# A change to a kernel

A Trainium2 kernel in raw Bass. Each change is traced through the code before it is run; then its result is given, and at the end why.

## The inputs

The reference program's inputs, by name, type and shape:

~~~text
x: float32 [2, 1024, 256]
ctx_1024: float32 [2, 154, 256]
fside_Bx16xSxS2_0: float32 [2, 16, 1024, 154]
mask_Bx16xSxS2_bk1: bool [2, 16, 1024, 154]
L0_attn_W_to: float32 [128, 256]
L0_attn_log_decay: float32 [64]
L0_attn_frequencies: float32 [64]
L0_attn_W_from: float32 [256, 128]
L0_attn_ln1_g: float32 [256]
L0_attn_ln1_b: float32 [256]
L0_attn_ln3_g: float32 [256]
L0_attn_ln3_b: float32 [256]
L0_attn_W_ffn1: float32 [1024, 256]
L0_attn_b_ffn1: float32 [1024]
L0_attn_W_ffn2: float32 [256, 1024]
L0_attn_b_ffn2: float32 [256]
L0_xattn_Wq: float32 [256, 256]
L0_xattn_bq: float32 [256]
L0_xattn_Wk: float32 [256, 256]
L0_xattn_bk: float32 [256]
L0_xattn_Wv: float32 [256, 256]
L0_xattn_bv: float32 [256]
L0_xattn_Wo: float32 [256, 256]
L0_xattn_bo: float32 [256]
L0_ffn_w1: float32 [1024, 256]
L0_ffn_conv_w: float32 [1024, 1, 3]
L0_ffn_conv_b: float32 [1024]
L0_ffn_w2: float32 [256, 1024]
L1_attn_Q: float32 [64, 256, 16]
L1_attn_K: float32 [64, 256, 16]
L1_attn_V: float32 [64, 256, 16]
L1_attn_W: float32 [256, 64, 16]
L1_xattn_q_weights: float32 [256, 16, 64]
L1_xattn_k_weights: float32 [256, 16, 64]
L1_xattn_v_weights: float32 [256, 16, 64]
L1_xattn_g_weights: float32 [256, 16, 64]
L1_xattn_g_bias: float32 [16, 64]
L1_xattn_o_weights: float32 [16, 64, 256]
L1_xattn_o_bias: float32 [256]
L1_ffn_w_gate: float32 [768, 256]
L1_ffn_w_up: float32 [768, 256]
L1_ffn_w_down: float32 [256, 768]
~~~

## The kernel

This version passes the check below. Parts that the changes do not touch are left out, as marked.

~~~python
from contextlib import ExitStack
import numpy as np
import concourse.bass as bass
from concourse import mybir
F32 = mybir.dt.float32
F32R = mybir.dt.float32r
BF16 = mybir.dt.bfloat16
U8 = mybir.dt.uint8
I16 = mybir.dt.int16
U16 = mybir.dt.uint16
ALU = mybir.AluOpType
ACT = mybir.ActivationFunctionType
AX = mybir.AxisListType
P = 128
B, S, D = 2, 1024, 256
N = B * S
NT = N // P
# ... lines 18 to 24 left out
EC = 8
# ... lines 26 to 33 left out
class Signals:
    def __init__(self, nc, ctx):
        self.nc, self.ctx, self.made = nc, ctx, {}
    def __call__(self, name):
        if name not in self.made:
            self.made[name] = self.ctx.enter_context(self.nc.semaphore(name.replace(".", "_")))
# ... lines 40 to 43 left out
    def wait_ge(self, name, value):
        if value > self.met.get(name, 0):
            self.met[name] = value
            self.eng.wait_ge(self.sem(name), value)
# ... lines 48 to 50 left out
    def add(self, *steps):
        for step in steps:
            kind = step[0]
            self.count[kind] = self.count.get(kind, 0) + 1
            self.number[step] = self.count[kind]
            self.steps.append(step)
# ... lines 57 to 155 left out
        bank, name, value = turn_room(k, L, T)
# ... lines 157 to 204 left out
        bank, half = turn_room(k, L, T)[0], net_half(L, T)
# ... lines 206 to 217 left out
def flips_tensor(e, w, k):
    sem = k.sem
    def flip(n):
        kind, srcs, dst, bank, by = k.flips[n]
# ... lines 222 to 226 left out
        if kind == "context":
            w.wait_ge("load.context", 32)
            w.wait_ge("ln.put", NT)
# ... lines 230 to 233 left out
        if kind == "w1i":
            w.wait_ge("identb", 1)
            w.wait_ge("tern.clip", 1)
            w.wait_ge("x.kept", len(k.ahead))
        if kind == "w2i":
            w.wait_ge("tern.clip", 2)
        if kind in ("qk", "v"):
            w.wait_ge("load." + kind, 32 if kind == "qk" else 16)
            w.wait_ge("t1.hb", EC * NT // 4)
            w.wait_ge("t1.tap", vector_chunk(NT // 4, 0))
            w.wait_ge("t1.xqT", NT // 2)
# ... lines 245 to 254 left out
        idn = k.identb if kind in ("w1i", "w2i") else k.ident
# ... lines 256 to 260 left out
    kind, srcs, dst, bank, by = k.flips[n]
    bank = k.room.get(("flip", n), (bank,))[0]
    return k.PS[:, bank, :] if srcs[0].dtype == F32 else k.PS[:, bank, :].bitcast(BF16), srcs[0].shape[0], srcs[0].shape[1]
def flip_source(k, n):
    kind, srcs, dst, bank, by = k.flips[n]
# ... lines 266 to 289 left out
def opening_tiles(k, sb, sc):
# ... lines 291 to 306 left out
    k.wj = sb("wj", [P, EC * D], scope=sc)
# ... lines 308 to 313 left out
    k.wr = [sb("t1", [P, EC * D], scope=sc), sb("t2", [P, DC * EC * P], scope=sc)]
    k.wi = [sb("t1i", [P, EC * D], BF16, scope=sc), sb("t2i", [P, DC * EC * P], BF16, scope=sc)]
def opening_order(k):
# ... lines 317 to 319 left out
    o.add(("open",), ("warm", 0))
    ahead, behind = [[(kind, 0, T0 + lane) for lane in range(LANES)] for T0 in (0, BT) for kind in ("stats",)]
    o.add(*ahead, *[("aggr", 0, T) for *_, T in ahead])
    for (*_, T), (*_, U) in zip(ahead, behind):
        o.add(("unit", 0, T), ("stats", 0, U), ("aggr", 0, U), ("turn", 0, T), ("warm", 1 + T), ("put", 0, T))
    for *_, U in behind:
        o.add(("unit", 0, U), ("turn", 0, U), ("warm", 1 + U), ("put", 0, U))
    o.add(("flip", 0), ("flip", 1), ("parameters",), ("coefficients",), ("spectrum", 0))
    o.meet()
def opening_sync(e, w, k):
    sem, a = k.sem, k.a
    def open_():
# ... lines 332 to 344 left out
        e.dma_start(k.wr[0][:, :].rearrange("p (c d) -> p c d", c=EC), a["L0_ffn_w1"].rearrange("(c p) d -> p c d", p=P)).then_inc(sem("load.ternary"), 16)
# ... lines 346 to 377 left out
def opening_vector(e, w, k):
    sem = k.sem
    def open_():
        w.wait_ge("zeroed", 2)
        e.tensor_copy(k.identb[:, :], k.ident[:, :]).then_inc(sem("identb"), 1)
# ... lines 383 to 441 left out
def opening_tensor(e, w, k):
    sem, at = k.sem, k.order.at
    def warm(n):
        w.wait_ge("zeroed", 2)
        w.wait_ge("blank", 1)
        blank = k.x0P["Wq"][:, 0, :]
        if n == 0:
            for _ in range(8):
                e.matmul(k.PS[:, 0, :], k.ident[:, :], blank, start=True, stop=True)
            return
        w.wait_ge("identb", 1)
        for _ in range(2):
            e.matmul(k.PS[:, 0, :], k.identb[:, :], blank.bitcast(BF16)[:, 0:512], start=True, stop=True)
# ... lines 455 to 463 left out
    return {"spectrum": spectrum, "warm": warm}
LAST = "ueueessnsunsnussnnnusuueununuennnnnssssssussusuueuuuut"
def recurrence_order(k):
# ... lines 467 to 485 left out
    k.x0flipped = sum(by == "scalar" for *_, by in k.flips)
    v = k.wi[0][:, :].rearrange("p (c d) -> p c d", c=EC)
# ... lines 488 to 491 left out
    for n, j in enumerate(range(0, EC, 2)):
        k.flip_of("w2i", [v[:, c, q * P:(q + 1) * P] for q in (j, j + 1) for c in range(DC)],
                  k.w2i[:, j:j + 2, :].rearrange("p q d -> p (q d)"), 6 + n % 2, "scalar")
    third = list(range(second[-1] + 1, len(k.flips)))
    k.flipped = sum(by == "scalar" for *_, by in k.flips)
# ... lines 497 to 542 left out
    needs["taps", 0] = [("put", 2, NT - 1)]
# ... lines 544 to 564 left out
GAPS = dict(value=26.5, piece=33.5, f0=3.5, f0l=8, sum1=14, shift1=6.5, turn1=4.5, up0=4.5, up=5.5, down0=6.5, down1=2, sum2=8.5, sum2l=17, shift2=6, turn2=16.5,
            turn2l=5, score=11, score1=2, top=18, top3=0.5, peak=7, mix=23, spread=11.5, normal=16.5, inv=0, back=0, out=3, sum3=18, shift3=33, r3=4.5)
# ... lines 567 to 585 left out
def network_chain(t):
# ... lines 587 to 591 left out
        for kind, wait in (*(beside if aside(L, t) else alone), ("put", 0)):
# ... lines 593 to 597 left out
    yield from norm(1, g["sum1"], g["shift1"], 0 if late else g["turn1"])
# ... lines 599 to 603 left out
def recurrence_vector(e, w, k):
    sem, at = k.sem, k.order.at
    def tern_scale():
        w.wait_ge("aside", 1)
        e.tensor_scalar(k.wsc[:, 2:4], k.PS[:, 0, 0:2], 1.0 / (D * EC * P), 1e-5, ALU.mult, ALU.max).then_inc(sem("tern.factor"), 1)
# ... lines 609 to 774 left out
def near_sums(T):
    g = GAPS
    yield g["mix"], ("n.mix", T)
    yield g["spread"], ("n.spread", T)
# ... lines 779 to 785 left out
        for kind, wait in (("sum", g["sum3"]), ("mean", 0), ("square", 0), ("root", 0), ("shift", g["shift3"]), ("side", 0)):
            yield wait, (kind, 3, T)
    else:
        for kind, wait in (("r", g["r3"]), ("stats", 0), ("aggr", 0), ("unit", 0)):
            yield wait, (kind, 3, T)
def near_tensor(e, w, k):
    sem, at, PS = k.sem, k.order.at, k.PS
# ... lines 793 to 805 left out
    def query(T):
# ... lines 807 to 810 left out
        for m in range(4):
            for c in range(DC):
                y = e.matmul(PS[:, 2 + n % 2, m * P:(m + 1) * P], k.x0P["Wq"][:, c, m * P:(m + 1) * P], k.XT[:, c, T * P:(T + 1) * P],
                             start=m == 0 and c == 0, stop=c == DC - 1, skip_group_check=True)
        y.then_inc(sem("n.query"), 1)
    def score(T, part):
# ... lines 817 to 823 left out
        for m in range(3) if part == 0 else (3,):
            for j in range(4):
                if part:
                    w.wait_ge("n.max", 16 * (n - 1) + 3 * (j + 1))
                y = e.matmul(PS[:, 4 + j, m % 3 * S2:(m % 3 + 1) * S2], k.nqT[32 * j:32 * j + 32, n % 2, m, :], k.nkT[32 * j:32 * j + 32, m, b, 0:S2],
                             start=True, stop=True, skip_group_check=True)
        y.then_inc(sem("n.score"), 1)
    def peak(T):
        n = at("n.query", T)
        w.wait_ge("n.max", 16 * n)
        for m in range(4):
            y = e.matmul(PS[:, 2 + n % 2, m * P:(m + 1) * P], k.nnm[:, m, :, :].rearrange("p j v -> p (j v)"), k.ident[:, :], start=False, stop=True, skip_group_check=True)
        y.then_inc(sem("n.peak"), 1)
    def turned(T):
        n, b = at("n.query", T), T // BT
        w.wait_ge("n.q", 2 * n)
        for m in range(4):
            for j in range(4):
                y = e.matmul(PS[:, 4 + j, m * P:(m + 1) * P], k.nkT[32 * j:32 * j + 32, m, b, 0:P], k.nqT[32 * j:32 * j + 32, n % 2, m, :],
                             start=True, stop=True, skip_group_check=True)
        y.then_inc(sem("n.turned"), 1)
        for m in range(4):
            for j in range(4):
                y = e.matmul(PS[32 * j:32 * j + 32, 2 + n % 2, m * P:(m + 1) * P], k.nkT[32 * j:32 * j + 32, m, b, P:P + 32], k.nqT[32 * j:32 * j + 32, n % 2, m, :],
                             start=True, stop=True, skip_group_check=True)
        y.then_inc(sem("n.turned"), 1)
    def mix(T):
# ... lines 851 to 854 left out
        for m in range(4):
            for j in range(4):
                e.matmul(PS[32 * j:32 * j + 32, 2 + n % 2, m * P:(m + 1) * P], k.nV[b][:, 4 * m + j, :], k.nPT[:, j, m * P:(m + 1) * P], start=m == 0, stop=False, skip_group_check=True)
        for m in range(4):
            y = e.matmul(PS[:, 2 + n % 2, m * P:(m + 1) * P], k.nVt[b][:, m, :, :].rearrange("p j v -> p (j v)"), k.nPt[:, m * P:(m + 1) * P],
                         start=False, stop=True, skip_group_check=True)
        y.then_inc(sem("n.mix"), 1)
    def spread(T):
# ... lines 863 to 866 left out
        y.then_inc(sem("n.spread"), 1)
# ... lines 868 to 882 left out
    return {"n.key": key, "n.value": value, "n.query": query, "n.score": score, "n.peak": peak, "n.turned": turned, "n.mix": mix, "n.spread": spread, "n.back": back, "n.out": out}
def near_scalar(e, w, k):
    sem, at, PS = k.sem, k.order.at, k.PS
# ... lines 886 to 891 left out
            y = e.activation(k.nqT[:, n % 2, m, :], PS[:, 2 + n % 2, m * P:(m + 1) * P], ACT.Identity, bias=k.x0qs[:, m:m + 1])
        y.then_inc(sem("n.q"), 1)
    def query(T):
        n = at("n.query", T)
        w.wait_ge("n.query", n)
        w.wait_ge("n.turned", 2 * (n - 2))
        queries(n)
    def peak(T):
        n = at("n.query", T)
        w.wait_ge("n.score", 2 * n)
        w.wait_ge("n.peak", n)
        queries(n)
    def turned(T):
        n = at("n.query", T)
        w.wait_ge("n.mix", n - 1)
        w.wait_ge("n.turned", 2 * n - 1)
        for j in range(4):
            e.activation(k.nPT[:, j, :], PS[:, 4 + j, :], ACT.Exp).then_inc(sem("n.exp"), 1)
        w.wait_ge("n.turned", 2 * n)
        e.activation(k.nPt[:, :], PS[:, 2 + n % 2, :], ACT.Exp).then_inc(sem("n.exp"), 1)
    def mix(T):
        n = at("n.query", T)
        w.wait_ge("n.mix", n)
        w.wait_ge("n.spread", n - 1)
        e.copy(k.nyS[:, :, :].rearrange("p m q -> p (m q)"), PS[:, 2 + n % 2, :]).then_inc(sem("n.yS"), 1)
    def back(T):
        n = at("n.query", T)
        w.wait_ge("n.back", n)
        w.wait_ge("n.out", n - 1)
        e.copy(k.nyT[:, :, :].rearrange("p c q -> p (c q)"), PS[:, 2 + n % 2, 0:D]).then_inc(sem("n.yT"), 1)
    return {"n.key": key, "n.query": query, "n.peak": peak, "n.turned": turned, "n.mix": mix, "n.back": back}
def near_vector(e, w, k):
    sem, at, PS = k.sem, k.order.at, k.PS
    def piece(b, i):
        w.wait_ge("n.value", b + 1)
        w.wait_ge("zero", 2)
        heads = lambda x: x.rearrange("p (h v) -> p h v", v=16)
        bv = heads(k.x0bv[:, :])
        if i == 0:
            e.tensor_tensor(k.nV[b][:, :, 0:16], heads(PS[:, 4 + b, 0:D]), bv, ALU.add)
            return
        j = i - 1
        y = e.tensor_tensor(k.nVt[b][32 * j:32 * j + KT, :, j, 0:16], heads(PS[0:KT, 4 + b, D:2 * D])[:, j:H:4, :], bv[0:KT, j:H:4, :], ALU.add)
        if i == 4:
            y.then_inc(sem("value.done"), 1)
    def top(T, i):
        n = at("n.query", T)
        m, j = (i % 3, i // 3) if i < 12 else (3, i - 12)
        w.wait_ge("n.peak", n - 1)
        w.wait_ge("n.score", 2 * n - (i < 12))
        e.tensor_reduce(k.nnm[:, m, j, 0:1], PS[:, 4 + j, m % 3 * S2:(m % 3 + 1) * S2], AX.X, ALU.max, negate=True).then_inc(sem("n.max"), 1)
    def inverse(T):
        n = at("n.query", T)
        w.wait_ge("n.spread", n)
        w.wait_ge("n.back", n - 1)
        e.reciprocal(k.nrl[:, :], PS[:, 2 + n % 2, :].rearrange("p (h v) -> p h v", v=32)[:, :, 16]).then_inc(sem("n.rl"), 1)
    def normal(T):
        n = at("n.query", T)
        own = PS[:, 2 + n % 2, :].rearrange("p (h v) -> p h v", v=32)
        w.wait_ge("n.rl", n)
        e.tensor_tensor(k.ny[:, :].rearrange("p (h v) -> p h v", v=16), own[:, :, 0:16], bass.AP(k.nrl, 0, [[H, P], [1, H], [0, 16]]), ALU.mult).then_inc(sem("n.y"), 1)
    def r(L, T):
        n = at("n.query", T)
        w.wait_ge("n.out", n)
        if aside(3, T - 1):
            w.wait_ge("ln.side", at("side", 3, T - 1))
        e.tensor_tensor(k.r4[:, lane_of(3, T), :], PS[:, 2 + n % 2, D:2 * D], k.xt(T), ALU.add).then_inc(sem("ln.r"), 1)
    return {"n.piece": piece, "n.top": top, "n.inverse": inverse, "n.normal": normal, "r3": r}
def ternary_tiles(k, sb, sc):
    k.hb = sb("hb", [P, B, EC, S + 2], scope=sc)
    k.cw = sb("cw", [P, EC, 4], scope=sc)
    k.s1 = sb("s1", [P, 2, 4, 4], scope=sc)
    k.s2 = sb("s2", [P, 2, 4, 4], scope=sc)
    k.tqT = sb("tqT", [P, 2, DC, 512], scope=sc)
    k.cv = sb("cv", [P, RING, 512], scope=sc)
    k.cd = sb("cd", [P, 2, 3, P], scope=sc)
    k.hs = sb("hs", [P, 2, 512, EC], scope=sc)
    k.mxt = sb("mxt", [P, 512], scope=sc)
    k.dg = sb("dg", [P, 4, P], scope=sc)
    k.rsb = sb("rsb", [P, 512], scope=sc)
# ... lines 972 to 977 stand in the diff
    return EC * 3 // 4 * u + j - j // 4
def chunk_of(n):
    u, r = divmod(n, EC * 3 // 4)
    return u, r + r // 3
def conv_slot(u, j):
    return EC * (u // 2 * 2 + 1) + j + 1 + (5 if u == 3 else u % 2 if by_tensor(j) else 0)
def ternary_begin():
    yield 0, ("taps", 0)
    yield 1, ("t1.steps", 0)
    for kind in ("t1.scale", "t1.round"):
        for T in range(4):
            yield 0 if T else 1, (kind, T)
    yield 1, ("t1.turn", 0, 0)
    yield 0, ("t1.turn", 0, 1)
def ternary_order(k):
    o = k.order
    blocks = NT // 4
    slots = {}
    def put(n, *steps):
        slots.setdefault(n, []).extend(steps)
    k.raw = [x[0:64, :] for x in (k.hb[:, 0, :, :].rearrange("p j s -> p (j s)")[:, 0:D * H], k.hb[:, 0, :, :].rearrange("p j s -> p (j s)")[:, D * H:2 * D * H],
                                  k.hb[:, 1, :, :].rearrange("p j s -> p (j s)")[:, 0:D * H])]
    n0 = len(k.flips)
    for m in range(3):
        v = k.raw[m].rearrange("q (d h) -> q h d", h=H)
        for c in range(DC):
            for hf in range(2):
                k.flip_of(("qk", "qk", "v")[m], [v[:, hf * 8 + q, c * P:(c + 1) * P] for q in range(8)], (m, c, hf), len(k.flips) % 3, "scalar")
    o.add(("taps", 1), ("t2.diagonals",))
    for u in range(blocks):
        for j in range(EC):
            put(conv_slot(u, j) + 1, ("t2.silu", u, j))
    for u in range(blocks):
        for j in range(EC):
            put(EC * u + j, ("t1.mm", u, j))
    for u in range(blocks):
        for j in range(EC):
            put(conv_slot(u, j), ("t2.conv", u, j))
    for u in range(blocks):
        n, across = ((18, 19), (19, 22), (34, 35), (39, 40))[u]
        put(n, ("t2.max", u))
        put(across, ("t2.across", u))
        put(across + 1, ("t2.steps", u), ("t2.diag", u))
        put(across + 2, ("t2.spread", u))
        for i, T in enumerate(range(4 * u, 4 * u + 4)):
            m = across + 3 + u % 2 - u // 3 + i
            put(m, ("t2.scale", T), ("t2.round", T))
            put(m + 1, ("t2.mm", T))
            put(m + 2, ("r", 4, T), ("stats", 4, T), ("aggr", 4, T))
            put(m + 3, ("unit", 4, T))
            put(m + 4, ("turn", 4, T), ("put", 4, T))
    for u in range(1, blocks):
        n = EC * (u - 1)
        put(n, ("t1.steps", u))
        for i, T in enumerate(range(4 * u, 4 * u + 4)):
            put(n + 1 + i, ("t1.scale", T))
            put(n + 2 + i, ("t1.round", T))
        put(n + 4, ("t1.turn", u, 0))
        put(n + 6, ("t1.turn", u, 1))
    n = EC * blocks + 2
    put(EC * 2 + 3, ("causal_load", 0))
    put(EC * 4 + 3, ("causal_load", 1))
    for i in range(12):
        put(n + 4 + (i // 2 if i < 8 else i // 2 + 1), ("flip", n0 + i))
    for kind, m in (("cq", 8), ("ck", 11), ("cv", 13)):
# ... lines 1043 to 1048 stand in the diff
    k.room["cv", 0, 0] = (7, "c.k", 1)
    k.first = {kind: sum(k.flips[x[1]][4] == "scalar" for x in o.steps if x[0] == "flip" and x[1] < n0 + 4 * i + 4) for i, kind in enumerate(("cq", "ck", "cv"))}
    convs = [x[1:] for x in o.steps if x[0] == "t2.conv"]
    k.conv_pe = [x for x in convs if by_tensor(x[1])]
    k.conv_dve = [x for x in convs if not by_tensor(x[1])]
    for T in range(NT):
        k.room["turn", 4, T] = (6, "ln.put", o.at("put", 4, T) - 1)
def ternary_vector(e, w, k):
    sem, at, PS = k.sem, k.order.at, k.PS
    def small(name, u, s, src, weight):
        e.tensor_reduce(s[:, 0, :], src, AX.X, ALU.max, apply_absolute_value=True).then_inc(sem(name), 1)
        w.wait_ge(name, 5 * u + 1)
        e.tensor_scalar(s[:, 0, :], s[:, 0, :], 1e-5, None, ALU.max).then_inc(sem(name), 1)
        w.wait_ge(name, 5 * u + 2)
        e.reciprocal(s[:, 1, :], s[:, 0, :]).then_inc(sem(name), 1)
        e.tensor_scalar(s[:, 3, :], s[:, 0, :], weight, 1.0 / 127.0, ALU.mult, ALU.mult).then_inc(sem(name), 1)
        w.wait_ge(name, 5 * u + 3)
        e.tensor_scalar(s[:, 2, :], s[:, 1, :], 127.0, None, ALU.mult).then_inc(sem(name), 1)
    def steps1(u):
        if u == 0:
            w.wait_ge("rec.out", BT)
        for T in range(4 * u, 4 * u + 4):
            if aside(3, T):
                w.wait_ge("ln.side", at("side", 3, T))
            else:
                w.wait_ge("ln.unit", at("unit", 3, T))
        small("t1.small", u, k.s1[:, u % 2, :, :], k.X[:, 4 * u * D:4 * (u + 1) * D].rearrange("p (t d) -> p t d", t=4), k.wsc[:, 2:3])
    def round1(T):
        w.wait_ge("t1.scale", T + 1)
        e.tensor_scalar(k.xs4[:, T % 4, :], k.xs4[:, T % 4, :], MAGIC, k.s1[:, T // 4 % 2, 3, T % 4:T % 4 + 1], ALU.subtract, ALU.mult).then_inc(sem("t1.round"), 1)
    def diagonals():
        w.wait_ge("load.ternary", 64)
        for q in range(2):
            for n in range(3):
                y = e.tensor_scalar(k.cd[:, q, n, :], k.ident[:, :], k.cw[:, 4 * q + 3, n:n + 1], None, ALU.mult)
        y.then_inc(sem("t2.diagonals"), 1)
    def conv(u, j):
        if by_tensor(j):
            return
        n = vector_chunk(u, j)
        y = k.cv[:, n % RING, :]
        w.wait_ge("zero", 3 + u // 2)
        w.wait_ge("t1.tap", n + 1)
        e.scalar_tensor_tensor(y, tap(k, u, j, 0), k.cw[:, j, 0:1], y, ALU.mult, ALU.add).then_inc(sem("t2.taps"), 1)
        w.wait_ge("t2.taps", 2 * k.conv_dve.index((u, j)) + 1)
        if u % 2 == 0:
            w.wait_ge("t1.hb", EC * (u + 1) + j + 1)
        e.scalar_tensor_tensor(y, tap(k, u, j, 2), k.cw[:, j, 2:3], y, ALU.mult, ALU.add).then_inc(sem("t2.taps"), 1)
    def most(u):
        w.wait_ge("t2.silu", at("t2.silu", u, EC - 1))
        w.wait_ge("t2.across", u)
        e.tensor_reduce(k.mxt[:, :], k.hs[:, u % 2, :, :], AX.X, ALU.max, apply_absolute_value=True).then_inc(sem("t2.max"), 1)
    def steps2(u):
        w.wait_ge("t2.across", u + 1)
        small("t2.small", u, k.s2[:, u % 2, :, :], PS[:, 3, :].rearrange("p (t q) -> p t q", t=4), k.wsc[:, 3:4])
    def diag(u):
        w.wait_ge("t2.small", 5 * (u + 1))
        w.wait_ge("t2.spread", u)
        inverse = bass.AP(k.s2, (u % 2 * 4 + 2) * 4, [[32, P], [1, 4], [0, P]])
        e.tensor_tensor(k.dg[:, :, :], bass.AP(k.ident, 0, [[P, P], [0, 4], [1, P]]), inverse, ALU.mult).then_inc(sem("t2.diag"), 1)
    def scale2(T):
        u, q = T // 4, T % 4
        w.wait_ge("t2.rsb", u + 1)
        w.wait_ge("t2.round", T - 1)
        e.tensor_tensor(k.hm_[:, T % 2, :, :], k.hs[:, u % 2, q * P:(q + 1) * P, :], bass.AP(k.rsb, q * P, [[512, P], [1, P], [0, EC]]), ALU.mult).then_inc(sem("t2.scale"), 1)
    def round2(T):
        w.wait_ge("t2.scale", T + 1)
        w.wait_ge("t2.mm", T - 1)
        e.tensor_scalar(k.hq[:, T % 2, :, :], k.hm_[:, T % 2, :, :], MAGIC, MAGIC, ALU.add, ALU.subtract).then_inc(sem("t2.round"), 1)
    def r(L, T):
        w.wait_ge("t2.mm", T + 1)
        e.scalar_tensor_tensor(k.r4[:, T % 2, :], PS[:, 4 + T % 2, 0:D], k.s2[:, T // 4 % 2, 3, T % 4:T % 4 + 1], k.xt(T), ALU.mult, ALU.add).then_inc(sem("ln.r"), 1)
    return {"t1.steps": steps1, "t1.round": round1, "t2.diagonals": diagonals, "t2.conv": conv, "t2.max": most, "t2.steps": steps2, "t2.diag": diag, "t2.scale": scale2, "t2.round": round2, "r4": r}
def tap(k, u, j, n):
    return k.hb[:, u // 2, j, u % 2 * 512 + n:u % 2 * 512 + n + 512]
def ternary_tensor(e, w, k):
    sem, at, PS = k.sem, k.order.at, k.PS
    def turn1(u, hf):
        w.wait_ge("t1.round", 4 * u + 2 * hf + 2)
        w.wait_ge("t1.xqT", at("t1.turn", u, hf) - 1)
        if u:
            w.wait_ge("ln.r", at("r", 3, NT - 1))
        for c in range(DC):
            for q in range(2):
                m = e.transpose(PS[:, 2 if u else 1, (2 * c + q) * P:(2 * c + q + 1) * P], k.xs4[:, 2 * hf + q, c * P:(c + 1) * P], k.ident[:, :])
        m.then_inc(sem("t1.turn"), 1)
    def mm1(u, j):
        n = EC * u + j + 1
        w.wait_ge("t1.xqT", 2 * u + 2)
        if n > 2:
            w.wait_ge("t1.hb", n - 2)
            before = divmod(n - 3, EC)
            if not by_tensor(before[1]):
                w.wait_ge("t1.tap", vector_chunk(*before) + 1)
        for c in range(DC):
            m = e.matmul(PS[:, n % 2, :], k.w1f[:, c, j * P:(j + 1) * P], k.tqT[:, u % 2, c, :], start=c == 0, stop=c == DC - 1)
        m.then_inc(sem("t1.mm"), 1)
    def conv(u, j):
        if not by_tensor(j):
            return
        w.wait_ge("zero", 3 + u // 2)
        w.wait_ge("t2.diagonals", 1)
        w.wait_ge("t1.hb", EC * (u + (u + 1) % 2) + j + 1)
        n = k.conv_pe.index((u, j))
        if n:
            w.wait_ge("t2.silu", at("t2.silu", *k.conv_pe[n - 1]))
        for n in range(3):
            m = e.matmul(PS[:, 7, :], k.cd[:, j // 4, n, :], tap(k, u, j, n), start=n == 0, stop=n == 2)
        m.then_inc(sem("t2.conv"), 1)
    def across(u):
        w.wait_ge("t2.max", u + 1)
        w.wait_ge("t2.rsb", u)
        for q in range(4):
            m = e.transpose(PS[:, 3, q * P:(q + 1) * P], k.mxt[:, q * P:(q + 1) * P], k.ident[:, :])
        m.then_inc(sem("t2.across"), 1)
# ... lines 1164 to 1169 stand in the diff
            w.wait_ge("ln.r", at("r", 4, T - 2))
# ... lines 1171 to 1177 stand in the diff
        if b:
            return
        w.wait_ge("net.from", 2 * BT)
        e.dma_start(k.cw[:, :, 0:3], a["L0_ffn_conv_w"].rearrange("(c p) o t -> p c (o t)", p=P)).then_inc(sem("load.ternary"), 16)
        e.dma_start(k.cw[:, :, 3], a["L0_ffn_conv_b"].rearrange("(c p) -> p c", p=P)).then_inc(sem("load.ternary"), 16)
    def scale1(T):
        u = T // 4
        w.wait_ge("t1.small", 5 * (u + 1))
        if u:
            w.wait_ge("t1.turn", at("t1.turn", u - 1, T % 4 // 2))
        e.activation(k.xs4[:, T % 4, :], k.xt(T), ACT.Identity, scale=k.s1[:, u % 2, 2, T % 4:T % 4 + 1], bias=k.magic[:, 0:1]).then_inc(sem("t1.scale"), 1)
    def turn1(u, hf):
        w.wait_ge("t1.turn", at("t1.turn", u, hf))
        if u >= 2:
            w.wait_ge("t1.mm", EC * (u - 1))
        e.copy(k.tqT[:, u % 2, :, hf * 256:(hf + 1) * 256], PS[:, 2 if u else 1, :].rearrange("p (c q) -> p c q", c=DC)).then_inc(sem("t1.xqT"), 1)
    def mm1(u, j):
        n = EC * u + j + 1
        w.wait_ge("load.ternary", 64)
        w.wait_ge("t1.mm", n)
        e.copy(tap(k, u, j, 1), PS[:, n % 2, :]).then_inc(sem("t1.hb"), 1)
        if by_tensor(j):
            return
        v = vector_chunk(u, j)
        if v >= RING:
            w.wait_ge("t2.silu", at("t2.silu", *chunk_of(v - RING)))
        e.activation(k.cv[:, v % RING, :], PS[:, n % 2, :], ACT.Identity, scale=k.cw[:, j, 1:2], bias=k.cw[:, j, 3:4]).then_inc(sem("t1.tap"), 1)
    def silu(u, j):
        dst = k.hs[:, u % 2, :, j]
        if u >= 2:
            w.wait_ge("t2.scale", 4 * (u - 1))
        if by_tensor(j):
            w.wait_ge("t2.conv", k.conv_pe.index((u, j)) + 1)
            e.activation(dst, PS[:, 7, :], ACT.Silu, bias=k.cw[:, j, 3:4]).then_inc(sem("t2.silu"), 1)
        else:
            v = vector_chunk(u, j)
            w.wait_ge("t2.taps", 2 * k.conv_dve.index((u, j)) + 2)
            e.activation(dst, k.cv[:, v % RING, :], ACT.Silu).then_inc(sem("t2.silu"), 1)
    def spread(u):
        w.wait_ge("t2.spread", u + 1)
        w.wait_ge("t2.scale", 4 * u)
        e.copy(k.rsb[:, :], PS[:, 3, :]).then_inc(sem("t2.rsb"), 1)
    return {"taps": taps, "t1.scale": scale1, "t1.turn": turn1, "t1.mm": mm1, "t2.silu": silu, "t2.spread": spread}
def ternary_pool(e, w, k):
    sem = k.sem
    def taps(b):
        w.wait_ge("net.down", 2 * BT)
        if b:
            w.wait_ge("n.mix", NT)
        e.memset(k.hb[:, b, :, 0:S + 2:S + 1], 0.0).then_inc(sem("zero"), 1)
    return {"taps": taps}
def causal_tiles(k, sb, sc, inner):
    k.YT = sb("YT", [P, HP, S], scope=sc)
    k.WzT = sb("WzT", [P, HP, D], scope=sc)
    k.fsrc = sb("fsrc", [P, 3 * IC * D], scope=sc)
    k.fraw = {n: k.fsrc[:, i * IC * D:(i + 1) * IC * D] for i, n in enumerate(("gate", "up", "down"))}
    k.cmask = sb("cmask", [P, P], scope=inner)
    k.cm0 = sb("cm0", [P, 2, 4], scope=inner)
    k.cnm = sb("cnm", [P, 2, 4], scope=inner)
    k.cl = sb("cl", [P, 2, 4], scope=inner)
    k.crl = sb("crl", [P, 2, 4], scope=inner)
    k.fam = sb("fam", [P, 16], scope=inner)
    k.fs = sb("fs", [P, 16], scope=inner)
    k.wqkv = [sb(f"w{n}T", [P, DC, H * 64], scope=inner) for n in "qkv"]
    for n, (kind, srcs, dst, bank, by) in enumerate(k.flips):
        if kind in ("qk", "v"):
            k.flips[n] = (kind, srcs, k.wqkv[dst[0]][:, dst[1], dst[2] * 512:(dst[2] + 1) * 512], bank, by)
    k.wz = k.YT[:, 6:8, :]
    k.wzp = [t[:, :, :].rearrange("p n d -> p (n d)") for t in (k.r4, k.xs4)]
    k.qT = [sb(f"qT{s}", [P, S], scope=inner) for s in range(2)]
    k.kT = [sb(f"kT{s}", [P, S], scope=inner) for s in range(2)]
    k.V = [sb(f"V{s}", [P, BT, P], scope=inner) for s in range(2)]
    k.px = [sb(f"px{s}", [P, 2, S], scope=inner) for s in range(2)]
    k.pT = [sb(f"pT{s}", [P, 2 * BT, P], scope=inner) for s in range(2)]
def causal_order(k):
    o = k.order
    n0 = len(k.flips)
    for n, p in enumerate(range(0, HP, 2)):
        k.flip_of("wz", [k.wzp[c][:, q * P:(q + 1) * P] for q in (p, p + 1) for c in range(DC)],
                  k.WzT[:, p:p + 2, :].rearrange("p q d -> p (q d)"), 4 + n % 2, ("vector", "scalar")[n % 2])
# ... lines 1258 to 1260 left out
    beside = [[] for _ in rounds]
# ... lines 1262 to 1321 left out
def tail_order(k):
# ... lines 1323 to 1338 left out
    chains = [[[("zout", T)], [("r", 5, T), ("stats", 5, T), ("aggr", 5, T)], [("unit", 5, T), ("turn", 5, T), ("put", 5, T)]] for T in range(BT, NT)]
    rounds = len(chains) + 2
    for n in range(rounds):
        o.add(*[step for i, chain in enumerate(chains) if 0 <= n - i < 3 for step in chain[n - i]])
        for _ in range(len(extra) * (n + 1) // rounds - len(extra) * n // rounds):
            o.add(*extra[_ + len(extra) * n // rounds])
    for T in range(BT, NT):
# ... lines 1346 to 1361 left out
        self.before = [sum(len(x) for x in self.tiles[:n]) for n in range(len(self.tiles) + 1)]
# ... lines 1363 to 1376 left out
def causal_groups(n):
    blocks = [(h, t, j) for h in (1, 0) for t, (_, qt) in enumerate(causal_rounds()[n]) for j in range(qt + 1)]
    return [blocks[i:i + 4] for i in range(0, len(blocks), 4)]
def causal_tensor(e, w, k):
    sem, at, PS, rounds = k.sem, k.order.at, k.PS, Rounds()
    def cq(u, blk):
        b, pair = u // HP, u % HP
        bank, name, value = k.room["cq", u, blk]
# ... lines 1385 to 1393 left out
        bank, name, value = k.room["ck", u, blk]
# ... lines 1395 to 1403 left out
        bank, name, value = k.room["cv", u, hf]
# ... lines 1405 to 1413 left out
    def cs(n):
        for t, u, qt, start in rounds.places(n):
# ... lines 1416 to 1418 left out
            for lo in [c0] + ([512] if c0 < 512 < c1 else []):
                hi = min(c1, (lo // 512 + 1) * 512)
                for h in range(2):
# ... lines 1422 to 1424 left out
                    y = e.matmul(PS[:, 2 * h + lo // 512, lo % 512:lo % 512 + hi - lo], k.qT[u % 2][rows_, qt * P:(qt + 1) * P], k.kT[u % 2][rows_, lo - c0:hi - c0],
                                 start=True, stop=True, skip_group_check=True)
                    if hi == c1:
                        y.then_inc(sem("c.score"), 1)
    def ct(n):
        starts = [start for *_, start in rounds.places(n)]
# ... lines 1431 to 1437 left out
    def cp(n):
        for i in range(len(causal_groups(n))):
            by, m, _ = k.piece["ct", n, i]
            w.wait_ge("c.pT." + by, m)
        w.wait_ge("c.y", n)
        for t, u, qt, start in rounds.places(n):
            w.wait_ge("c.v", at("cv", u, qt // 4))
            c = causal_column(n, t) * P
            for j in range(qt + 1):
                for h in range(2):
                    y = e.matmul(PS[h * 64:(h + 1) * 64, 6, c:c + P], k.V[u % 2][:, j, h * 64:(h + 1) * 64], k.pT[n % 2][:, (1 - h) * BT + start + j, :],
                                 start=j == 0, stop=j == qt, skip_group_check=True)
        y.then_inc(sem("c.pv"), 1)
    def zout(T):
        t, bank = T % BT, TAIL_BANKS[T % LANES]
# ... lines 1453 to 1464 left out
def causal_scalar(e, w, k):
    sem, at, PS, rounds = k.sem, k.order.at, k.PS, Rounds()
    def cq(u, blk):
        w.wait_ge("c.qmm", at("cq", u, blk))
        w.wait_ge("t2.conv", len(k.conv_pe))
# ... lines 1470 to 1491 left out
    def turned(n, i):
        group, (_, _, m) = causal_groups(n)[i], k.piece["ct", n, i]
# ... lines 1494 to 1508 left out
def causal_vector(e, w, k):
    sem, at, PS, rounds = k.sem, k.order.at, k.PS, Rounds()
# ... lines 1511 to 1522 left out
    earlier = {}
# ... lines 1524 to 1537 left out
    def ct(n):
        group, (_, _, m) = causal_groups(n)[2], k.piece["ct", n, 2]
# ... lines 1540 to 1572 left out
def causal_sync(e, w, k):
    sem, a = k.sem, k.a
    def load(part):
        if part < 2:
            w.wait_ge("t2.silu", k.order.at("t2.silu", *((1, EC - 1), (3, 3))[part]))
# ... lines 1578 to 1612 left out
def cross_order(k):
    o = k.order
    o.add(("x.clear",), ("x.fetch", 1), ("x.query", 0, 0), ("x.query", 0, 1))
    for g in range(NT + 1):
        new, old = g < NT, g > 0
# ... lines 1618 to 1632 left out
            o.add(("turn", 6, g - 2), ("put", 6, g - 2), ("f.tile", g - 2))
        if old:
            o.add(("x.mix", g - 1, 0), ("x.mix", g - 1, 1))
        if g + 1 < NT:
# ... lines 1637 to 1641 left out
        if g + 2 < NT:
            o.add(("x.fetch", g + 2))
    T = NT - 1
# ... lines 1645 to 1656 left out
def cross_tensor(e, w, k):
    sem, at, PS = k.sem, k.order.at, k.PS
# ... lines 1659 to 1664 left out
        bank = kept("x.key", m)
# ... lines 1666 to 1671 left out
        bank = kept("x.value", b, p0)
# ... lines 1673 to 1677 left out
        bank = kept("x.tail", p0)
# ... lines 1679 to 1693 left out
        bank, name, value = k.xroom["x.query", g, hf]
        w.wait_ge(name, value)
        project("q", g, hf, bank).then_inc(sem("x.query"), 1)
    def score(g, n):
        b = g // BT
        w.wait_ge("x.qT", at("x.query", g, 1))
        for h in range(GROUP * n, min(H, GROUP * (n + 1))):
# ... lines 1701 to 1703 left out
            y = e.matmul(PS[:, bank, c], k.xqT[r0:r0 + 64, m, :], k.xkT[r0:r0 + 64, m, b * S2:(b + 1) * S2], start=True, stop=True, skip_group_check=True)
        y.then_inc(sem("x.score"), 1)
    def turn(g, n):
        bank, name, value = k.xroom["x.turn", g, n]
# ... lines 1708 to 1714 left out
        bank, name, value = k.xroom["x.gate", g, hf]
        w.wait_ge(name, value)
        project("g", g, hf, bank).then_inc(sem("x.gate"), 1)
    def mix(g, tail):
        b = g // BT
        banks = [k.xroom["x.mix", g, n][0] for n in range(2)]
        if tail:
            for m in range(HP):
                r0 = m % 2 * 64
                y = e.matmul(PS[:, banks[m % 2], m // 2 * P:(m // 2 + 1) * P], k.xVt[b][r0:r0 + 64, m, :], k.xPT[r0:r0 + 64, 16 + m // 2, :],
                             start=False, stop=True, skip_group_check=True)
# ... lines 1726 to 1731 left out
        for m in range(HP):
            for j in range(2):
                h = m * 2 + j
                e.matmul(PS[j * 64:(j + 1) * 64, banks[m % 2], m // 2 * P:(m // 2 + 1) * P], k.xV[b][:, h * 64:(h + 1) * 64], k.xPT[:, h, :],
                         start=m < 2, stop=False, skip_group_check=True)
# ... lines 1737 to 1746 left out
    sem, at, PS = k.sem, k.order.at, k.PS
# ... lines 1748 to 1776 left out
        bank = k.xroom["x.gate", g, hf][0]
# ... lines 1778 to 1786 left out
    sem, at, PS = k.sem, k.order.at, k.PS
# ... lines 1788 to 1880 left out
def swiglu_order(k):
# ... lines 1882 to 1884 left out
    def project(s, v):
        return [*[("f.mm", s, v, m) for m in range(HALF)], ("f.max", s, v)]
# ... lines 1887 to 1912 left out
    chains = [[("f.round", T), ("f.down", T), ("r", 7, T), ("stats", 7, T), ("aggr", 7, T), ("unit", 7, T), ("store", T)] for T in range(NT)]
    late = (0, 1, 2, 2, 2, 3, 3)
    for n in range(NT + late[-1]):
        o.add(*[step for T in range(NT) for step, gap in zip(chains[T], late) if T + gap == n])
# ... lines 1917 to 1919 left out
def swiglu_sync(e, w, k):
# ... lines 1921 to 1924 left out
    def end():
        for lane in range(LANES):
            w.wait_ge(f"store{lane}", 16 * NT // LANES)
    return {"store": store, "end": end}
SCALES = (2, 4, 6, 11, 15)
def swiglu_vector(e, w, k):
    sem, at, PS = k.sem, k.order.at, k.PS
# ... lines 1932 to 1958 left out
    def acc(n):
        if n == 0:
            w.wait_ge("f.tile", NT)
# ... lines 1962 to 2021 left out
def swiglu_tensor(e, w, k):
    sem, at, PS = k.sem, k.order.at, k.PS
# ... lines 2024 to 2030 left out
    def mm(h, v, m):
        n, i, m = at("f.mm", h, v, m), v // 2, v % 2 * HALF + m
# ... lines 2033 to 2036 left out
        x.then_inc(sem("f.mm"), 1)
# ... lines 2038 to 2045 left out
    return {"f.gm": gm, "f.step": step, "f.mm": mm, "f.down": down}
def swiglu_scalar(e, w, k):
    sem, at, PS = k.sem, k.order.at, k.PS
# ... lines 2049 to 2054 left out
    def mm(h, v, m):
        n, i, m = at("f.mm", h, v, m), v // 2, v % 2 * HALF + m
        w.wait_ge("f.mm", n)
# ... lines 2058 to 2078 left out
    return {"f.in": input_, "f.mm": mm, "f.even": even, "f.up": up_, "f.second": second, "f.round": round_}
# ... lines 2080 to 2109 left out
def build(nc, a, out):
    ctx = ExitStack()
    with ctx:
# ... lines 2113 to 2118 left out
        k.PS = ctx.enter_context(nc.psum_tensor("PS", [P, 8, 512], F32))
        k.X = sb("X", [P, NT * D])
# ... lines 2121 to 2132 left out
        k.identb = sb("identb", [P, P], BF16)
# ... lines 2134 to 2140 left out
        k.w1f = sb("w1f", [P, DC, EC * P], scope=early)
        k.w2i = sb("w2i", [P, EC, D], BF16, scope=early)
# ... lines 2143 to 2156 left out
        k.xam = sb("xam", [P, NT])
# ... lines 2158 to 2218 left out
~~~

## The check

Each version is built for the chip and then run in the instruction-level simulator with its race detector on. The run must end, and the outputs must be finite and agree with the reference within bounds. A version can fail by a data race, a semaphore race, a deadlock, NaN or inf, wrong values, a read of memory that it has not written, or a refusal by the build. The simulator fills memory that was never written with NaN and refuses most reads of bytes that still belong to an earlier tile.

## Change 1, to the kernel above

~~~diff
--- before.py
+++ after.py
@@ -972,6 +972,7 @@
     k.hm_ = sb("hm_", [P, WIDE, P, EC], scope=sc)
     k.hq = sb("hq", [P, WIDE, P, EC], BF16, scope=sc)
 RING = 9
+WARM = range(31, 45)
 def by_tensor(j):
     return j % 4 == 3
 def vector_chunk(u, j):
@@ -1043,6 +1044,8 @@
         put(n + m, (kind, 0, 0))
     for n in sorted(slots):
         o.add(*slots[n])
+        if n in WARM:
+            o.add(("t.warm", n))
     o.meet()
     k.room["cq", 0, 0] = (7, "t2.silu", o.at("t2.silu", 3, EC - 1))
     k.room["ck", 0, 0] = (7, "c.q", 1)
@@ -1164,6 +1167,9 @@
     def spread(u):
         w.wait_ge("t2.diag", u + 1)
         e.matmul(PS[:, 3, :], k.ones[:, :], k.dg[:, :, :].rearrange("p t q -> p (t q)"), start=True, stop=True).then_inc(sem("t2.spread"), 1)
+    def warm(n):
+        for _ in range(4):
+            e.matmul(PS[:, 4, D:2 * D], k.identb[:, :], k.w2i[:, 0, :], start=True, stop=True, skip_group_check=True)
     def mm2(T):
         w.wait_ge("t2.round", T + 1)
         if T >= 2:
@@ -1171,7 +1177,7 @@
         for j in range(EC):
             m = e.matmul(PS[:, 4 + T % 2, 0:D], k.hq[:, T % 2, :, j], k.w2i[:, j, :], start=j == 0, stop=j == EC - 1)
         m.then_inc(sem("t2.mm"), 1)
-    return {"t1.turn": turn1, "t1.mm": mm1, "t2.conv": conv, "t2.across": across, "t2.spread": spread, "t2.mm": mm2}
+    return {"t1.turn": turn1, "t1.mm": mm1, "t2.conv": conv, "t2.across": across, "t2.spread": spread, "t2.mm": mm2, "t.warm": warm}
 def ternary_scalar(e, w, k):
     sem, at, a, PS = k.sem, k.order.at, k.a, k.PS
     def taps(b):
~~~

### Trace

1. The diff, in order.
 - Hunk 1: `WARM = range(31, 45)`, fourteen slot numbers.
 - Hunk 2: after each slot's steps, `("t.warm", n)` is added for n = 31..44. No buffer is touched here.
 - Hunk 3: `warm(n)` issues four matmuls from `k.identb` and `k.w2i[:, 0, :]` into `PS[:, 4, D:2 * D]`, bank 4, columns 256..511, with `start=True`. It has no wait and no increment.
 - Hunk 4: the tensor engine's table gains `"t.warm"`.

2. Are the operands legal and written? `identb` is [128,128] BF16 and `w2i[:, 0, :]` is [128,256] BF16. The output is 256 fp32 per partition, 1 KiB inside one 2 KiB bank. `identb` is written in the opening, and PE has waited for `identb` in its own `warm` and the `w1i` flip. `mm2(0)` reads all `w2i[:, j, :]` at slot 23, before slot 31, so the first warm is not the first reader of row 0. Sound as far as printed; the lines that order the w2i copies before `mm2` are left out.

3. Which slots use bank 4? `m = across + 3 + u % 2 - u // 3 + i`, `mm` at m+1, `r` at m+2.
 - u=1: across 22, m = 26..29. `mm2(6)` at 29, `r(6)` at 30; `mm2(7)` at 30, `r(7)` at 31.
 - u=2: across 35, m = 38..41. `mm2(8)` at 39, `r(8)` at 40; `mm2(9)` at 40; `mm2(10)` at 41, `r(10)` at 42; `mm2(11)` at 42.
 - u=3: across 40, m = 43..46. `mm2(12)` at 44, `r(12)` at 45; the last, `mm2(15)`, at 47.
 Even T writes `PS[:, 4, 0:D]`, and the vector engine's `r` reads `PS[:, 4 + T % 2, 0:D]`. Thus bank 4 is live inside the WARM slots.

4. Does `start=True` damage sums in bank 4? The Trainium skill's PSUM page says it clears written-bits over the whole bank on the written quadrants, not the data. All eight matmuls of one `mm2` stand in one step, and the warm step comes after it, never between them. The next group begins with its own `start=j == 0`. The finished columns 0..255 keep their data, so no value changes this way.

5. Could a warm matmul run while the vector engine reads bank 4? First trip, warm(31): `r(6)` reads bank 4. The last `mm2` before it is T=7, which waits for `at("r", 4, 5)` only. Slot 31's other PE step, `t1.mm(3,7)`, waits on `t1.xqT`, `t1.hb` and `t1.tap`. Whether a tap chain happens to cover `r(6)` is not settled by these names, so the middle trip is firmer.

6. Middle trip, T=8. PE, slot 39: `mm2(8)` increments `t2.mm` to 9, then flips n0+2 and n0+3, then warm(39). PE, slot 40: `mm2(9)` waits `t2.round` 10 and `ln.r` for T=7; then `across(3)` waits `t2.max` 4 and `t2.rsb` 3; flips follow, then warm(40). Vector: `round2(9)` and `most(3)` are slot 39 work, and `r(8)` is slot 40. `r(8)` needs `t2.mm` 9, already reached. The waits PE meets concern work placed before `r(8)`, not `r(8)` itself. The flips' unprinted bank waits concern banks 0..2, and their copies are the scalar engine's.

7. Where does PE first wait for `r(8)`? At `mm2(10)`, `w.wait_ge("ln.r", at("r", 4, T - 2))`, slot 41, after warm(40). Hence warm(40) writes bank 4 on all four quadrants with nothing ordering it against the vector read of bank 4. The same holds at T=10: warm(41) directly follows `mm2(10)`, whose completion releases `r(10)`; PE next asks for `r(10)` only at `mm2(12)`, slot 44. Warm(44) against `r(12)` repeats it.

8. Do disjoint columns save it? Columns 256..511 against 0..255 never overlap in bytes. The PSUM page of the Trainium skill says a TensorE write and a VectorE read in the same bank and quadrant collide even at disjoint columns, and that guarding goes by bank × quadrant. The columns do not close this.

9. Deadlock or semaphore trouble? Warm neither waits nor increments, so no count shifts and no cycle arises. PE order cannot block on it. Banks 0..2, 3 and 7 are untouched.

10. Weighing: values, written memory and operand shapes come out sound. The unordered same-bank pair warm(40)/`r(8)`, repeated at warm(41)/`r(10)`, is a PSUM bank conflict. It should be reported as a race; the remaining doubt is whether the detector judges by bank or by bytes.

Verdict before the run: it fails with a data race (chance of passing: 13 in 100).

### Result

The version failed with a data race.

~~~text
PsumBankConflict: PSUM bank conflict (core 0): PE WRITE(PS) and the earlier DVE READ(PS) both use PSUM bank 4, partitions 0-31, and nothing orders them: the earlier instruction is DVE instruction #2582 and engine PE is only synchronized with DVE instructions through #2581.
Prior Instruction I-18100 : DVE TensorScalarPtr wait:S[t2_mm]>=7 out=[dt.float32@r4_set:[[1024, 128], [1, 256]]] in=[dt.float32@PS_set+2048:[[4096, 128], [1, 256]], dt.float32@s2_set+30:[[32, 128], [1, 1]], dt.float32@X_set+1536:[[4096, 128], [1, 256]]] op0=AluOpType.mult reverse0=False op1=AluOpType.add reverse1=False apply_transpose=False is_tensor_scalar_addr=False is_scalar_tensor_tensor=True is_tensor_tensor_scan=False negate_second_output=False  update:S[ln_r]++1
Current Instruction I-2823 :  PE Matmult out=[dt.float32@PS_set+2304:[[4096, 128], [1, 256]]] in=[dt.bfloat16@w2i_set:[[2048, 128], [1, 256]], dt.bfloat16@identb_set:[[128, 128], [1, 128]]] start_tensor_calc=True stop_tensor_calc=True tile_size=(128, 128) tile_position=(0, 0) 
~~~

## Trying a fix

Step 10 found the fault; the message reports step 5's pair first. The prior DVE read, with `t2_mm>=7` and X offset 1536, is `r(6)` (#2582); the PE write at `PS_set+2304` is `warm(31)`, PE being synchronized only through #2581.

~~~diff
--- before.py
+++ after.py
@@ -1046,5 +1046,5 @@
         o.add(*slots[n])
         if n in WARM:
-            o.add(("t.warm", n))
+            o.add(("t.warm", n, o.count["t2.mm"]))
     o.meet()
     k.room["cq", 0, 0] = (7, "t2.silu", o.at("t2.silu", 3, EC - 1))
@@ -1168,7 +1168,8 @@
         w.wait_ge("t2.diag", u + 1)
         e.matmul(PS[:, 3, :], k.ones[:, :], k.dg[:, :, :].rearrange("p t q -> p (t q)"), start=True, stop=True).then_inc(sem("t2.spread"), 1)
-    def warm(n):
+    def warm(n, T):
+        w.wait_ge("ln.r", at("r", 4, T - 2))
         for _ in range(4):
-            e.matmul(PS[:, 4, D:2 * D], k.identb[:, :], k.w2i[:, 0, :], start=True, stop=True, skip_group_check=True)
+            e.matmul(PS[:, 4 + T % 2, D:2 * D], k.identb[:, :], k.w2i[:, 0, :], start=True, stop=True, skip_group_check=True)
     def mm2(T):
         w.wait_ge("t2.round", T + 1)
~~~

Each warm step takes the bank of the next `mm2` and its wait, so the last read of that bank is over. At slots 39 to 44 the banks are 5, 4, 5, 4, 4, 5, and each awaited `r` stands earlier in the order, so no cycle is expected. The next `mm2` rewrites the bank before its `r` is released. The main doubt is the left-out dispatch of a step with two arguments, likely generic. Chance of passing: 88 in 100.

The patched version passed the check.

The pass confirms that no reported conflict remains and that the order holds; no chip ran it. The patch cures the fault and keeps all fourteen warm steps of four matmuls. It gives up warms that overlap an unfinished `r` of their bank, and a fixed bank 4. Of the two waits of `mm2`, a warm step takes only the `ln.r` wait, not the one for `t2.round`. That the writer is `warm(31)` was inferred.

## Why change 1 failed

The rule is bank × quadrant, as the message and the Trainium skill's PSUM page give it: a tensor write and a vector read there need an order even at disjoint columns. In the passing kernel the next PE write to bank 4 after `mm2(6)` is `mm2(8)`, which waits for `at("r", 4, T - 2)`. By that page an overlap on a chip raises `PSUM_COLLISION` and can corrupt the read.

The trace in hindsight. The verdict before the run was right. Steps 7 and 8 decided it, through the missing `ln.r` wait and the bank rule. The reported reader is `r(6)`, not the `r(8)` that was relied on.

Step 5 is false in one place and likely false in a second. "waits for `at("r", 4, 5)` only": `mm2(7)` also waits for `t2.round` 8. "Slot 31's other PE step, `t1.mm(3,7)`": slot 31 also holds `("turn", 4, 5)`, whose code is left out and which is likely PE work too. Step 5 left the first trip open; the message settles that nothing orders `r(6)` before the reported write.

Step 7 is false in "warm(41) directly follows `mm2(10)`": flips n0+6 and n0+7 also stand in slot 41, between the two, and their bank waits are left out. Its "only at `mm2(12)`, slot 44" rests on left-out code as well: `("turn", 4, 10)` stands before `mm2(12)` in that slot and may wait for work that follows `r(10)`. Step 6 relied partly on unprinted flip waits. No message reported the pairs at T = 8, 10 and 12.

Step 10's doubt is settled: the detector judges by bank. The patched version still writes bank 4 in some slots, but each warm step now waits for the last `r` of its bank.

To carry over. When filler matmuls are added to a PSUM bank whose other columns are in use, list every other engine's accesses to that bank in the same quadrants, including those of earlier slots that may still be running, as `r(6)` of slot 30 was, and find the wait, on either side, that orders each against the filler. Disjoint columns do not replace such a wait.
